# A change to a kernel

A Trainium2 kernel in raw Bass. Each change is traced through the code before it is run; then its result is given, and at the end why.

## The inputs

The reference program's inputs, by name, type and shape:

~~~text
L0_attn_hidden_states: float32 [1, 2048, 256]
L0_attn_in_proj_w: float32 [256, 8512]
L0_attn_conv_w: float32 [4352, 4]
L0_attn_conv_b: float32 [4352]
L0_attn_dt_bias: float32 [64]
L0_attn_A_log: float32 [64]
L0_attn_D_param: float32 [64]
L0_attn_norm_w: float32 [4096]
L0_attn_out_proj_w: float32 [4096, 256]
L0_ffn_lut: float32 [16]
L0_ffn_gate_idx: int32 [688, 256]
L0_ffn_up_idx: int32 [688, 256]
L0_ffn_down_idx: int32 [256, 688]
~~~

## The kernel

This version passes the check below. Parts that the changes do not touch are left out, as marked.

~~~python
from contextlib import ExitStack
import concourse.bass as bass
from concourse import mybir
F32 = mybir.dt.float32
F32R = mybir.dt.float32r
I32 = mybir.dt.int32
ALU = mybir.AluOpType
ACT = mybir.ActivationFunctionType
P = 128
L = 2048
D = 256
KT = D // P
INTER = 688
MT = -(-INTER // P)
LUT = 16
H, HP, N = 64, 64, 128
DI = H * HP
TT = 512
NT = L // TT
CH = P
NC = L // CH
CPT = TT // CH
PAIRS = H // 2
TAPS = 4
EPS = 1e-5
def split_matmul(nc, out, l_hi, l_lo, r_hi, r_lo, start, stop, skip=False):
    nc.tensor.matmul(out, l_hi, r_hi, start=start, stop=False, skip_group_check=skip)
    nc.tensor.matmul(out, l_hi, r_lo, start=False, stop=False, skip_group_check=skip)
    return nc.tensor.matmul(out, l_lo, r_hi, start=False, stop=stop, skip_group_check=skip)
# ... lines 30 to 35 stand in the diff
        self.sg, self.h, self.hi, self.lo = sg, h, hi, lo
        self.gate_done = sem(name + "_gate_done")
        self.up_done = sem(name + "_up_done")
        self.silu_done = sem(name + "_silu_done")
# ... lines 40 to 45 stand in the diff
        T, m = divmod(k, MT)
        if m == 0:
            pe.wait_ge(self.ready, KT * (T + 1))
        for what, b, done in (("gate", k % 2, self.gate_done), ("up", 2 + k % 2, self.up_done)):
            if what == "up" and m == MT - 1:
                break
            if k >= 2:
                pe.wait_ge(self.h_done, k - 1)
            for kt in range(KT):
                cols = slice(T * TT, (T + 1) * TT)
                last = split_matmul(self.nc, self.bank(b), self.w[what + "_hi"][:, kt, m * P:(m + 1) * P],
                                    self.w[what + "_lo"][:, kt, m * P:(m + 1) * P], self.xh[:, kt, cols],
                                    self.xl[:, kt, cols], start=(kt == 0), stop=(kt == KT - 1))
# ... lines 59 to 68 stand in the diff
                                start=(m == 0 and s % 2 == 0), stop=(m == MT - 1), skip=True)
        last.then_inc(self.down_done, 1)
    def scalar_silu(self, act, k):
        act.wait_ge(self.gate_done, k + 1)
        if k >= 2:
            act.wait_ge(self.h_done, k - 1)
        self.nc.scalar.activation(self.sg[:, k % 2, :], self.bank(k % 2), ACT.Silu).then_inc(self.silu_done, 1)
    def scalar_hi(self, act, k):
# ... lines 77 to 84 stand in the diff
        self.nc.gpsimd.tensor_tensor(self.lo[:, k % 3, :], self.h[:, k % 2, :], self.hi[:, k % 3, :].bitcast(F32),
# ... lines 86 to 93 stand in the diff
            return
        dve.wait_ge(self.up_done, ups(k))
        self.nc.vector.tensor_tensor(self.h[:, k % 2, :], self.bank(2 + k % 2), self.sg[:, k % 2, :],
                                     ALU.mult).then_inc(self.h_done, 1)
    def vector_add(self, dve, T):
        dve.wait_ge(self.down_done, MT * (T + 1))
        for b in range(2):
            rows = self.x[:, T * CPT + 2 * b:T * CPT + 2 * b + 2, :]
            last = self.nc.vector.scalar_tensor_tensor(rows, self.bank(4 + b).rearrange("p (s d) -> p s d", s=2), 0.5,
                                                       rows, ALU.mult, ALU.add)
        last.then_inc(self.x_done, 1)
class TileNorm:
    def __init__(self, nc, name, sem, sb, x, xn, xT_hi, xT_lo, banks, ident):
        self.nc, self.x, self.xn, self.hi, self.lo, self.banks, self.ident = nc, x, xn, xT_hi, xT_lo, banks, ident
# ... lines 108 to 113 left out
        self.step = sem(name + "_step")
        self.steps = 0
        self.var_ready = sem(name + "_var_ready")
        self.sd_ready = sem(name + "_sd_ready")
        self.normed = sem(name + "_normed")
        self.turned = sem(name + "_turned")
        self.hi_done = sem(name + "_hi_done")
        self.lo_done = sem(name + "_lo_done")
# ... lines 122 to 142 left out
    def vector_rstd(self, dve, n, first, last):
        nc, c = self.nc, slice(first, last)
# ... lines 145 to 155 left out
    def normalise_of(self, s):
        self.nc.vector.tensor_scalar(self.xn[:, s % CPT, :], self.x[:, s, :], self.mv[:, s, 0:1],
                                     self.rs[:, s:s + 1], ALU.subtract, ALU.mult).then_inc(self.normed, 1)
    def tensor_turn(self, pe, T, banks=None):
# ... lines 160 to 167 left out
    def scalar_hi(self, act, T, banks=None):
        banks = banks or self.banks
        act.wait_ge(self.turned, T + 1)
        for kt in range(KT):
            self.nc.scalar.activation(self.hi[:, kt, T * TT:(T + 1) * TT], banks[kt],
                                      ACT.Copy).then_inc(self.hi_done, 1)
    def vector_lo(self, dve, T, banks=None):
# ... lines 175 to 177 left out
    def lo_of(self, dve, T, kt, banks=None):
        banks = banks or self.banks
        dve.wait_ge(self.hi_done, KT * T + kt + 1)
        self.nc.vector.tensor_tensor(self.lo[:, kt, T * TT:(T + 1) * TT], banks[kt],
                                     self.hi[:, kt, T * TT:(T + 1) * TT].bitcast(F32),
                                     ALU.subtract).then_inc(self.lo_done, 1)
def macaron(nc, x, w_in, conv_w, conv_b, dt_bias, a_log, d_param, norm_w, w_out, lut, gate_idx, up_idx, down_idx, out):
# ... lines 185 to 189 left out
    sem = lambda name: ctx.enter_context(nc.semaphore(name))
# ... lines 191 to 193 left out
    x1_dram = nc.dram_tensor("x1_scratch", (P, NC, D), F32, kind="Internal").ap()
    cum_dram = nc.dram_tensor("cum_scratch", (H, L), F32, kind="Internal").ap()
    e_dram = nc.dram_tensor("e_scratch", (H, L), F32, kind="Internal").ap()
    ffn_w_shapes = {"gate": [P, KT, MT * P], "up": [P, KT, MT * P], "down": [P, MT, D]}
# ... lines 198 to 200 left out
    psum = ctx.enter_context(nc.psum_tensor("psum", [P, 8, TT], F32))
    bank = lambda b: psum[:, b, :]
# ... lines 203 to 215 left out
    idx = {"gate": sb("gate_idx_sb", [P, MT, D], I32), "up": sb("up_idx_sb", [P, MT, D], I32),
           "down": sb("down_idx_sb", [P, KT, MT * P], I32)}
# ... lines 218 to 236 left out
    for n in ("gate_lo", "up_hi", "up_lo"):
        w3[n] = sbu(n + "3", ffn_w_shapes[n[:-3]], F32R)
        sbu(n + "3_rest", [P, L - KT * MT * P], F32)
    for n in ("down_hi", "down_lo"):
# ... lines 241 to 251 left out
    x3 = sbu("x_res3", [P, NC, D], F32)
# ... lines 253 to 257 left out
    picked = sbu("picked", [P, 2, MT * D], F32)
# ... lines 259 to 263 left out
    wo_raw = sb("wo_raw", [P, 2, D], F32)
# ... lines 265 to 268 left out
    wo_hi = sb("wo_hi", [P, GP, D], F32R)
    wo_lo = sb("wo_lo", [P, GP, D], F32R)
# ... lines 271 to 274 left out
    f_h = sb("ffn1_hidden", [P, 2, TT], F32)
    f_hi = sb("ffn1_hidden_hi", [P, 3, TT], F32R)
    f_lo = sb("ffn1_hidden_lo", [P, 3, TT], F32R)
    x_res = sb("x_res1", [P, NC, D], F32)
    xn = sb("xn1", [P, CPT, D], F32)
# ... lines 280 to 287 left out
    ln1 = TileNorm(nc, "ln1", sem, sb, x_res, xn, xT_hi, xT_lo, [bank(6), bank(7)], ident)
    ln2 = TileNorm(nc, "ln2", sem, sb, x_res, xn, xT_hi, xT_lo, [bank(6), bank(7)], ident)
# ... lines 290 to 296 left out
    xn3 = sbu("xn3", [P, CPT, D], F32)
    ln3 = TileNorm(nc, "ln3", sem, sbu, x3, xn3, xT_hi, xT_lo, [bank(6), bank(7)], ident)
    rms_ve, rms_sd, rms_t, rms = [sbu(n, [P, NC], F32) for n in ("rms_ve", "rms_sd", "rms_t", "rms")]
    under.close()
    ffn2 = TickFfn(nc, "ffn2", sem, bank, x3, xT_hi, xT_lo, ln3.lo_done, w3, f3_sg, f3_h, f3_hi, f3_lo)
# ... lines 302 to 307 left out
    xdt = sb("xdt", [P, 2, CPT, 2, HP], F32)
    xend = sb("xend", [P, CPT, 2, HP], F32)
    inner = sb("inner", [P, 2, CPT - 1, 2, HP], F32)
    carry = sb("carry", [P, 2, GP, 2, HP], F32)
# ... lines 312 to 319 left out
    names = ("lut_in pad_done const_done picked_done picked_used w_hi_done w_lo_done spilled "
             "gate_done up_done silu_done h_done f_hi_done f_lo_done down_done x_done x1_out "
# ... lines 322 to 325 left out
    (lut_in, pad_done, const_done, picked_done, picked_used, w_hi_done, w_lo_done, spilled,
     gate_done, up_done, silu_done, h_done, f_hi_done, f_lo_done, down_done, x_done, x1_out,
# ... lines 328 to 330 left out
     cum_ready, end_ready, decays_done, cum_turned, cumT_done) = [sem(n) for n in names.split()]
    x_in = [sem(f"x_in{g}") for g in range(NT)]
    idx_in = {n: sem(n + "_idx_in") for n in ORDER}
    names = ("x_proj x_evac conv_step conv_done xs_done g_proj g_evac sg_done x_turned xdt_done xend_done "
             "states_done scan_step off_done off_scaled relu_done exp_done M_done diag_done v_done hid_done sq_done squares_done "
             "out_done mixed_done xw_hi_done xw_lo_done gw_hi_done gw_lo_done wo_done")
    (x_proj, x_evac, conv_step, conv_done, xs_done, g_proj, g_evac, sg_done, x_turned, xdt_done, xend_done,
     states_done, scan_step, off_done, off_scaled, relu_done, exp_done, M_done, diag_done, v_done, hid_done, sq_done, squares_done,
     out_done, mixed_done, xw_hi_done, xw_lo_done, gw_hi_done, gw_lo_done, wo_done) = [sem("loop_" + n) for n in names.split()]
    cum_in, xw_in, wo_in = [[sem(f"{n}{i}") for i in range(2)] for n in ("cum_in", "xw_in", "wo_in")]
    e_in, gw_in = [sem(f"e_in{i}") for i in range(2)], sem("gw_in")
    x1_in, w_back, rows_out = sem("x1_in"), sem("w_back"), sem("rows_out")
    sums_psum, rms_var, rms_sd_ready, rms_step = sem("sums_psum"), sem("rms_var"), sem("rms_sd_ready"), sem("rms_step")
# ... lines 344 to 349 stand in the diff
    DT_BANKS, Z_BANK = (3, 3, 2, 4), 3
    CUM_BANKS, TOTAL_BANKS, ROW_BANKS = (3, 7), (3, 6), ((3, 2), (6, 7))
    gate_bank = lambda k: 2 * k % 3
    up_bank = lambda k: (2 * k + 1) % 3
    AHEAD = 8
    G_TICKS = (4, 7)
    WO_TICKS = (5, 6, 12, 15)
    X_SLOTS = (5, 7, 7, 9)
    G_SLOTS = (6, 8)
    def dec_psum(n):
        return psum[:, dec_bank[n]:dec_bank[n] + 3, :].rearrange("p b c -> p (b c)")
    def beside(part):
        return w["gate" + part][:, :, (MT - 1) * P + HP:(MT - 1) * P + HP + TAIL]
    def up_tail(part):
        return w["up" + part][:, :, (MT - 1) * P:INTER].bitcast(F32)
    def tile(t):
        return slice(t * TT, (t + 1) * TT)
    def by_chunk(b):
        return bank(b).rearrange("p (c h) -> p c h", h=H)
    def batch(b):
        return slice(b * BC_CH, (b + 1) * BC_CH)
# ... lines 371 to 385 left out
    def rms_chunks(n):
        return slice(0, 3 * CPT) if n == 0 else slice(3 * CPT, NC)
# ... lines 388 to 393 left out
    def per_chunk_head(table, v):
        j, t = at_slot(v)
        p = pair_of(v)
        return table[:, t * CPT:(t + 1) * CPT, 2 * p:2 * p + 2].unsqueeze(3).to_broadcast([P, CPT, 2, HP])
# ... lines 398 to 402 left out
    with nc.Block() as block:
        @block.sync
        def _(sp):
# ... lines 406 to 433 left out
                    sp.wait_ge(xw_lo_done, p - 1)
                sp.dma_start(xw_raw[:, p % 2], w_in_t[:, :, col:col + P]).then_inc(xw_in[p % 2], 16)
            def load_g_weights(q):
                half = GP * P // 2
                if q >= 1:
                    sp.wait_ge(gw_lo_done, q)
                sp.dma_start(gw_raw[:], w_in_t[:, :, q * half:(q + 1) * half]).then_inc(gw_in, 16)
            def load_wo(p):
                if p >= 2:
                    sp.wait_ge(wo_lo_done, p - 1)
                sp.dma_start(wo_raw[:, p % 2], w_out[p * P:(p + 1) * P, :]).then_inc(wo_in[p % 2], 16)
            def spill(i):
                sp.wait_ge(w_hi_done, i + 1)
# ... lines 447 to 452 stand in the diff
                sp.wait_ge(x_done, T + 1)
                sp.dma_start(x1_dram[:, T * CPT:(T + 1) * CPT, :], x_res[:, T * CPT:(T + 1) * CPT, :]).then_inc(x1_out, 16)
            def store_rows(b):
                sp.wait_ge(cumT_done, BATCH * 2 * (b + 1))
                for i in range(BATCH):
                    sp.dma_start(cum_dram[:, tile(b * BATCH + i)], zT[0:H, i, :]).then_inc(cum_out, 16)
                    sp.dma_start(e_dram[:, tile(b * BATCH + i)], eT[0:H, i, :]).then_inc(cum_out, 16)
            def rows_stored(v):
                return 16 * 2 * BATCH * (at_slot(v)[1] // BATCH + 1)
            def load_cum(v):
                head = 2 * pair_of(v)
                if v == 0:
                    sp.wait_ge(down_done, FFN_TICKS)
# ... lines 466 to 473 left out
            def load_e(v):
                head = 2 * pair_of(v)
                sp.wait_ge(off_scaled, nth(v - 2))
                for h in range(2):
                    sp.dma_start(e_row[h * HP:(h + 1) * HP, v % 2, :],
                                 e_dram[head + h:head + h + 1, tile(at_slot(v)[1])].partition_broadcast(HP)
# ... lines 480 to 496 left out
            for s in range(-8, ALL):
# ... lines 498 to 504 left out
                if s < 0 or g == GROUPS - 1:
                    continue
# ... lines 507 to 534 left out
            for part in ("down_hi", "down_lo"):
                sp.dma_start(w3[part][:].bitcast(F32), w_dram[part]).then_inc(w_back, 16)
            for T in range(NT):
                sp.wait_ge(ffn2.x_done, T + 1)
                sp.dma_start(out_rows[:, T * CPT:(T + 1) * CPT, :],
                             x3[:, T * CPT:(T + 1) * CPT, :]).then_inc(rows_out, 16)
            sp.wait_ge(rows_out, 16 * NT)
        @block.scalar
        def _(act):
            def weights_hi(i):
                act.wait_ge(picked_used, (i + 1) * LUT)
                nc.scalar.activation(w[ORDER[i] + "_hi"][:].rearrange("p a b -> p (a b)"), dec_psum(ORDER[i]),
                                     ACT.Copy).then_inc(w_hi_done, 1)
            def ffn_hi(k):
# ... lines 549 to 555 stand in the diff
                    act.wait_ge(h_done, k - 1)
                nc.scalar.activation(f_sg[:, k % 2, :], bank(gate_bank(k)), ACT.Silu).then_inc(silu_done, 1)
            def split_x_hi(p):
                act.wait_ge(xw_in[p % 2], (p // 2 + 1) * 16)
                act.wait_ge(picked_used, len(ORDER) * LUT)
                j = p % GP
                nc.scalar.activation(xw_hi[:, :, j * P:(j + 1) * P], xw_raw[:, p % 2], ACT.Copy).then_inc(xw_hi_done, 1)
            def split_g_hi(q):
                cols = slice(q % 2 * 2 * P, (q % 2 + 1) * 2 * P)
                act.wait_ge(gw_in, (q + 1) * 16)
                act.wait_ge(picked_used, len(ORDER) * LUT)
                nc.scalar.activation(gw_hi[:, :, cols], gw_raw[:], ACT.Copy).then_inc(gw_hi_done, 1)
            def scale_wo(p):
# ... lines 569 to 571 left out
                nc.scalar.activation(wo_raw[:, p % 2, :], wo_raw[:, p % 2, :], ACT.Copy,
                                     scale=norm_sb[:, p:p + 1]).then_inc(wo_done, 1)
                act.wait_ge(wo_done, p + 1)
                nc.scalar.activation(wo_hi[:, p % GP, :], wo_raw[:, p % 2, :], ACT.Copy).then_inc(wo_hi_done, 1)
            def evac_bc(T, banks):
                for bc in range(2):
# ... lines 578 to 583 left out
                    nc.scalar.activation(to, bank(banks[bc]), ACT.Identity, bias=bias_bc[:, bc:bc + 1],
# ... lines 585 to 590 left out
            def evac_B_tok(T, b):
                act.wait_ge(B_turned, T + 1)
                nc.scalar.activation(B_tok[:, T * CPT:(T + 1) * CPT, :], bank(b).rearrange("p (c n) -> p c n", n=N),
                                     ACT.Copy).then_inc(B_tok_done, 1)
# ... lines 595 to 612 left out
            def rows(b):
                for i in range(BATCH):
                    act.wait_ge(cum_turned, b * BATCH + i + 1)
                    nc.scalar.activation(zT[0:H, i, :], psum[0:H, ROW_BANKS[b][i], :], ACT.Copy).then_inc(cumT_done, 1)
                    nc.scalar.activation(eT[0:H, i, :], psum[0:H, ROW_BANKS[b][i], :], ACT.Exp).then_inc(cumT_done, 1)
            def before_hi(k):
                for T in range(NT - 1):
                    if k == MT * (T + 1) + 2:
                        ln2.scalar_sqrt(act, T + 1, T * CPT, (T + 1) * CPT)
                    if k == MT * (T + 1) + 3:
# ... lines 623 to 629 left out
            def after_hi(k):
                if k < GP:
                    split_x_hi(k)
                elif k in G_TICKS:
                    split_g_hi(G_TICKS.index(k))
                elif k in WO_TICKS:
# ... lines 636 to 652 left out
                if k == 23:
                    silu_bc(2)
                    rows(0)
# ... lines 656 to 691 left out
            def evac_g(v, how=ACT.Copy):
                act.wait_ge(g_proj, nth(v))
                act.wait_ge(hid_done, nth(v - 8))
                nc.scalar.activation(sg[:, v % 8, :], bank(G_BANK), how).then_inc(g_evac, 1)
# ... lines 696 to 714 left out
            def evac_x(v):
                act.wait_ge(x_proj, nth(v))
                act.wait_ge(v_done, nth(v - 7))
                nc.scalar.activation(xs[:, v % 7, :], bank(X_BANK + v % 2), ACT.Identity,
# ... lines 719 to 728 left out
            nc.scalar.activation(w_bc_hi[:], w_bc_raw[:], ACT.Copy).then_inc(w_small_hi, 1)
            nc.scalar.activation(w_dt_hi[:, :, 0:H], w_dt_raw[:], ACT.Copy).then_inc(w_small_hi, 1)
# ... lines 731 to 735 left out
            nc.scalar.activation(beside("_hi"), up_tail("_hi"), ACT.Copy).then_inc(tail_done, 1)
            weights_hi(2)
            for k in range(FFN_TICKS):
# ... lines 739 to 745 left out
            for s in range(-8, ALL):
                if s < -5:
                    fill(s)
                    continue
                if s == 0:
                    rows(1)
# ... lines 752 to 759 left out
                elif alive(s + 3):
                    relus(s + 3)
                if alive(s + 8):
                    evac_g(s + 8, ACT.Silu if phase else ACT.Copy)
# ... lines 764 to 774 left out
            ln3.scalar_hi(act, 0, [bank(b) for b in turn_banks(0)])
            rms_sqrt(1)
            for k in range(FFN_TICKS):
                if k >= 1:
                    ffn2.scalar_hi(act, k - 1)
                ffn2.scalar_silu(act, k)
                T = k // MT + 1
                if k % MT == 1 and T < NT:
                    ln3.scalar_sqrt(act, T + 1, T * CPT, (T + 1) * CPT)
                if k % MT == 3 and T < NT:
                    ln3.scalar_hi(act, T)
            ffn2.scalar_hi(act, FFN_TICKS - 1)
        @block.gpsimd
        def _(pool):
            nc.gpsimd.memset(idx["gate"][:, MT - 1, :], -1).then_inc(pad_done, 1)
            nc.gpsimd.memset(idx["up"][:, MT - 1, :], -1).then_inc(pad_done, 1)
            nc.gpsimd.memset(idx["down"][:, :, INTER:], -1).then_inc(pad_done, 1)
            nc.gpsimd.memset(ident[:], 0.0).then_inc(const_done, 1)
            nc.gpsimd.memset(upper[:], 1.0).then_inc(const_done, 1)
            nc.gpsimd.memset(ones[:], 1.0).then_inc(const_done, 1)
            pool.wait_ge(const_done, 3)
            nc.gpsimd.affine_select(out=ident[:], in_=ident[:], compare_op=ALU.not_equal, fill=1.0, base=0,
                                    pattern=[[-1, P]], channel_multiplier=1).then_inc(const_done, 1)
            nc.gpsimd.affine_select(out=upper[:], in_=upper[:], compare_op=ALU.is_ge, fill=0.0, base=0,
                                    pattern=[[1, P]], channel_multiplier=-1).then_inc(const_done, 1)
            nc.gpsimd.memset(w_dt_hi[:].bitcast(F32), 0.0)
            nc.gpsimd.memset(w_dt_lo[:].bitcast(F32), 0.0).then_inc(w_dt_pad, 1)
            pool.wait_ge(w_small_hi, 2)
            pool.wait_ge(w_dt_pad, 1)
            nc.gpsimd.tensor_tensor(w_bc_lo[:], w_bc_raw[:], w_bc_hi[:].bitcast(F32), ALU.subtract).then_inc(w_small_lo, 1)
# ... lines 805 to 810 stand in the diff
                nc.gpsimd.tensor_tensor(f_lo[:, k % 3, :], f_h[:, k % 2, :], f_hi[:, k % 3, :].bitcast(F32),
                                        ALU.subtract).then_inc(f_lo_done, 1)
            def split_x_lo(p):
                j = p % GP
                pool.wait_ge(xw_hi_done, p + 1)
                nc.gpsimd.tensor_tensor(xw_lo[:, :, j * P:(j + 1) * P], xw_raw[:, p % 2],
                                        xw_hi[:, :, j * P:(j + 1) * P].bitcast(F32), ALU.subtract).then_inc(xw_lo_done, 1)
            def split_g_lo(q):
                cols = slice(q % 2 * 2 * P, (q % 2 + 1) * 2 * P)
                pool.wait_ge(gw_hi_done, q + 1)
                nc.gpsimd.tensor_tensor(gw_lo[:, :, cols], gw_raw[:], gw_hi[:, :, cols].bitcast(F32),
                                        ALU.subtract).then_inc(gw_lo_done, 1)
            def sum_halos(v):
                t, pairs, n = v // GP % NT, slice(pair_of(v), pair_of(v) + GP), sums_before(v)
# ... lines 825 to 839 left out
            def split_wo_lo(p):
# ... lines 841 to 843 left out
                nc.gpsimd.tensor_tensor(wo_lo[:, p % GP, :], wo_raw[:, p % 2, :], wo_hi[:, p % GP, :].bitcast(F32),
                                        ALU.subtract).then_inc(wo_lo_done, 1)
            def split_hid(v):
# ... lines 847 to 853 left out
                nc.gpsimd.tensor_tensor(hid_lo[:], hid[:, v % 2, :], hid_hi[:, v % 2, :].bitcast(F32),
                                        ALU.subtract).then_inc(hid_lo_done, 1)
            def split_x(p):
                cols = slice(p % GP * P, (p % GP + 1) * P)
# ... lines 858 to 861 left out
            def split_g(q):
                cols = slice(q % 2 * 2 * P, (q % 2 + 1) * 2 * P)
# ... lines 864 to 867 left out
            def split_wo(p):
                pool.wait_ge(wo_in[p % 2], (p // 2 + 1) * 16)
                nc.gpsimd.tensor_tensor(wo_raw[:, p % 2, :], wo_raw[:, p % 2, :], norm_sb[:, p:p + 1].to_broadcast([P, D]),
# ... lines 871 to 894 left out
            for k in range(1, FFN_TICKS + 1):
# ... lines 896 to 898 left out
                elif k - 1 in G_TICKS:
                    split_g_lo(G_TICKS.index(k - 1))
                elif k - 1 in WO_TICKS:
# ... lines 902 to 904 left out
            for s in range(-8, ALL):
# ... lines 906 to 917 left out
                if s < 0 or g == GROUPS - 1:
                    continue
# ... lines 920 to 926 left out
            for k in range(FFN_TICKS):
                ffn2.pool_lo(pool, k)
        @block.vector
        def _(dve):
# ... lines 931 to 936 left out
                    dve.wait_ge(picked_used, step - 1)
                nc.vector.tensor_scalar(picked[:, step % 2, :], idx[n][:].rearrange("p a b -> p (a b)"), float(k),
                                        lut_sb[:, k:k + 1], ALU.is_equal, ALU.mult).then_inc(picked_done, 1)
            def weights_lo(i, third):
                n = ORDER[i]
                dve.wait_ge(w_hi_done, i + 1)
                c = slice(third * TT, (third + 1) * TT)
                nc.vector.tensor_tensor(w[n + "_lo"][:].rearrange("p a b -> p (a b)")[:, c], dec_psum(n)[:, c],
                                        w[n + "_hi"][:].rearrange("p a b -> p (a b)").bitcast(F32)[:, c],
                                        ALU.subtract).then_inc(w_lo_done, 1)
            def stats1(s):
                if s % CPT == 0:
                    dve.wait_ge(x_in[s // CPT], 16)
# ... lines 950 to 963 stand in the diff
                    rows = x_res[:, T * CPT + 2 * b:T * CPT + 2 * b + 2, :]
                    last = nc.vector.scalar_tensor_tensor(rows, bank(4 + b).rearrange("p (s d) -> p s d", s=2), 0.5, rows,
                                                          ALU.mult, ALU.add)
                last.then_inc(x_done, 1)
            def spread_d():
                dve.wait_ge(chan_in, 64)
                heads = d_rows[:].rearrange("p (k two) -> p k two", two=2)
                for half in range(2):
                    rows = slice(half * HP, (half + 1) * HP)
                    nc.vector.tensor_copy(d_sb[rows, :], heads[rows, :, half]).then_inc(d_done, 1)
            def stats2(T):
                dve.wait_ge(x_done, T + 1)
                ln2.vector_stats(T)
# ... lines 977 to 980 left out
            def taps_bc(T, bc, b):
                at = conv_B[:, T % 2, :] if bc == 0 else CT[:, tile(T)]
                dve.wait_ge(bc_evac, 2 * T + bc + 1)
                for step in range(TAPS - 1):
# ... lines 985 to 988 left out
                    elif T > 0:
# ... lines 990 to 998 left out
            def mask_CB(T, b):
                dve.wait_ge(CB_psum, T + 1)
                nc.vector.tensor_tensor(CB[:, T * CPT:(T + 1) * CPT, :], bank(b).rearrange("p (c i) -> p c i", i=CH),
# ... lines 1002 to 1014 left out
            def dt_plus_one(b):
# ... lines 1016 to 1018 left out
                chain(nc.vector.scalar_tensor_tensor(ez[:], ez1[:], -1.0, ez[:], ALU.add, ALU.subtract))
                chain(nc.vector.tensor_tensor(zmax[:], zmax[:], ez[:], ALU.subtract))
# ... lines 1021 to 1030 left out
            def to_end_arg(b):
                dve.wait_ge(cum_ready, b + 1)
                dve.wait_ge(total_psum, b + 1)
                nc.vector.tensor_tensor(zmax[:], by_chunk(TOTAL_BANKS[b]), CUM[:, batch(b), :],
                                        ALU.subtract).then_inc(end_ready, 1)
# ... lines 1036 to 1038 left out
                if k == 19:
                    dt_sum(0)
                if k == 20:
                    copy_cum(0)
                if k == 21:
                    to_end_arg(0)
            def after_mult(k):
                for T in range(NT - 1):
                    b = MT * (T + 1)
                    if k == b + 1:
                        ffn_add(T)
                        stats2(T)
                    if k == b + 2:
# ... lines 1052 to 1057 stand in the diff
                    taps_bc(0, 0, 6)
                    taps_bc(0, 1, 7)
                if k == 12:
                    mask_CB(0, 7)
                if k == 16:
                    taps_bc(1, 0, 6)
                    taps_bc(1, 1, 7)
                if k == 17:
                    dt_arg(0)
                if k == 18:
                    mask_CB(1, 7)
# ... lines 1069 to 1074 stand in the diff
                    ffn_add(NT - 1)
                    stats2(NT - 1)
                    mask_CB(2, 7)
                    normalise2(NT - 1)
                if s == -7:
                    ln2.vector_lo(dve, NT - 1)
                if s == -5:
                    taps_bc(3, 0, 6)
                if s == -4:
                    dt_arg(1)
                    taps_bc(3, 1, 7)
                if s == -3:
                    dt_plus_one(1)
# ... lines 1088 to 1108 left out
            def times_dt(v):
# ... lines 1110 to 1114 left out
                nc.vector.tensor_tensor(xdt[:, v % 2], psum[:, XT_BANK, :].rearrange("p (c h q) -> p c h q", h=2, q=HP),
                                        per_chunk_head(DT, v), ALU.mult).then_inc(xdt_done, 1)
            def to_chunk_end(v):
# ... lines 1118 to 1121 left out
                nc.vector.tensor_tensor(xend[:, 0:n], psum[:, XT_BANK, 0:n * P].rearrange("p (c h q) -> p c h q", h=2, q=HP),
# ... lines 1123 to 1130 left out
            def scan(v, c):
# ... lines 1132 to 1144 left out
                for h in range(2):
# ... lines 1146 to 1151 left out
                    nc.vector.scalar_tensor_tensor(after, before, scalar_of(CHUNK_DECAY, v, chunk, h),
                                                   psum[:, ST_BANK, c * P + h * HP:c * P + (h + 1) * HP],
                                                   ALU.mult, ALU.add).then_inc(scan_step, 1)
            def scale_off(v):
                dve.wait_ge(off_done, nth(v))
                dve.wait_ge(e_in[v % 2], (v // 2 + 1) * 32)
                cols = slice(CH if at_slot(v)[1] == 0 else 0, TT)
                nc.vector.tensor_tensor(psum[:, Y_BANK, cols], psum[:, Y_BANK, cols], e_row[:, v % 2, cols],
                                        ALU.mult).then_inc(off_scaled, 1)
            def skip_path(v):
# ... lines 1162 to 1166 left out
                nc.vector.scalar_tensor_tensor(hid[:, v % 2, :], xs[:, v % 7, :], d_sb[:, p:p + 1], bank(Y_BANK),
# ... lines 1168 to 1184 left out
            def rms_variance(n):
# ... lines 1186 to 1189 left out
                nc.vector.tensor_scalar(rms_ve[:, c], bank(G_BANK)[:, c], 1.0 / DI, EPS, ALU.mult,
# ... lines 1191 to 1199 left out
            def second_residual(T):
                dve.wait_ge(x1_in, 16)
                dve.wait_ge(mixed_turned, T + 1)
                for s in range(T * CPT, (T + 1) * CPT):
                    half = psum[:, mixed_banks(T)[s % CPT // 2], s % 2 * D:(s % 2 + 1) * D]
# ... lines 1205 to 1216 left out
            for i in range(len(ORDER)):
                for k in range(LUT):
# ... lines 1219 to 1228 left out
                        ln1.normalise_of(k - 6)
                    if i == 1 and 10 <= k < 13:
                        weights_lo(0, k - 10)
                    if i == 1 and 13 <= k < 13 + KT:
                        ln1.lo_of(dve, 0, k - 13)
                    if i == 2 and k in (2, 4, 6):
                        weights_lo(1, k // 2 - 1)
                    if (i, k) == (2, 8):
                        dve.wait_ge(w_lo_done, 6)
                        nc.vector.tensor_copy(beside("_lo"), up_tail("_lo")).then_inc(tail_done, 1)
            for third in range(3):
                weights_lo(2, third)
# ... lines 1241 to 1246 stand in the diff
                    ln1.vector_lo(dve, (k + 1) // 2)
                after_mult(k)
            dve.wait_ge(d_done, 2)
            for s in range(-8, ALL):
                if s == -3:
                    dve.wait_ge(x1_out, 16 * NT)
                    dve.wait_ge(ln2.normed, NC)
                    dve.wait_ge(ln2.turned, NT)
                if s == ALL - 3:
                    rms_variance(0)
                if alive(s + 7):
                    conv_tap(s + 7, 0)
# ... lines 1259 to 1276 left out
                if alive(s + 2):
                    scan(s + 2, 3)
                if alive(s + 2):
                    masked(s + 2)
                    scale_off(s + 2)
                if s == ALL - 2:
                    rms_scale(0)
                    second_residual(0)
                    third_norm(0)
                if s >= 0 and s % GP == GP - 1:
                    add_out(s)
                prep(s)
            rms_variance(1)
# ... lines 1290 to 1295 stand in the diff
                if k % MT == 0 and T < NT:
                    second_residual(T)
                if k == 1:
                    rms_scale(1)
                if k % MT == 2 and T < NT:
# ... lines 1301 to 1306 stand in the diff
            def decode(i, k):
                n = ORDER[i]
                if n == "down" and k == 0:
                    pe.wait_ge(w_lo_done, 3)
                rows, cols = idx[n].shape[1], idx[n].shape[2] // P
                step = i * LUT + k
                pe.wait_ge(picked_done, step + 1)
                for c in range(cols):
                    for r in range(rows):
                        block_at = c * rows + r
                        src = picked[:, step % 2, (r * cols + c) * P:(r * cols + c + 1) * P]
                        last = nc.tensor.matmul(dec_psum(n)[:, block_at * P:(block_at + 1) * P], src, ident[:],
                                                start=(k == 0 and block_at % 4 == 0), stop=(k == LUT - 1),
                                                is_transpose=True, skip_group_check=True)
                last.then_inc(picked_used, 1)
            def turn1(T):
                pe.wait_ge(ln1.lo_done, KT * T)
                ln1.tensor_turn(pe, T)
            def ffn_in(k):
                T, m = divmod(k, MT)
                if k == 0:
                    pe.wait_ge(w_lo_done, 6)
                    pe.wait_ge(tail_done, 2)
                if m == 0:
                    pe.wait_ge(ln1.lo_done, KT * (T + 1))
                for what, b, done in (("gate", gate_bank(k), gate_done), ("up", up_bank(k), up_done)):
                    if what == "up" and m == MT - 1:
                        break
                    if what == "gate" and k >= 2:
                        pe.wait_ge(h_done, k - 1)
                    if what == "up" and k >= 1:
                        pe.wait_ge(silu_done if m > 0 else h_done, k)
                    for kt in range(KT):
                        last = split_matmul(nc, bank(b), w[what + "_hi"][:, kt, m * P:(m + 1) * P],
                                            w[what + "_lo"][:, kt, m * P:(m + 1) * P], xT_hi[:, kt, tile(T)],
                                            xT_lo[:, kt, tile(T)], start=(kt == 0), stop=(kt == KT - 1))
# ... lines 1343 to 1354 stand in the diff
                                        start=(m == 0 and s % 2 == 0), stop=(m == MT - 1), skip=True)
                last.then_inc(down_done, 1)
            def proj_bc(T, banks):
                if T == 0:
                    pe.wait_ge(w_small_lo, 2)
                pe.wait_ge(ln2.lo_done, KT * (T + 1))
                for bc in range(2):
                    for kt in range(KT):
                        last = split_matmul(nc, bank(banks[bc]), w_bc_hi[:, kt, bc * N:(bc + 1) * N],
                                            w_bc_lo[:, kt, bc * N:(bc + 1) * N], xT_hi[:, kt, tile(T)],
                                            xT_lo[:, kt, tile(T)], start=(kt == 0), stop=(kt == KT - 1))
                    last.then_inc(bc_proj, 1)
            def turn_B(T, b):
                pe.wait_ge(bc_ready, 2 * T + 1)
                for c in range(CPT):
                    last = nc.tensor.transpose(bank(b)[:, c * N:(c + 1) * N], conv_B[:, T % 2, c * CH:(c + 1) * CH], ident[:])
                last.then_inc(B_turned, 1)
            def make_CB(T, b):
                pe.wait_ge(bc_ready, 2 * T + 2)
                for c in range(CPT):
                    tok = (T * CPT + c) * CH
                    last = nc.tensor.matmul(bank(b)[:, c * CH:(c + 1) * CH], conv_B[:, T % 2, c * CH:(c + 1) * CH],
                                            CT[:, tok:tok + CH], start=True, stop=True)
                last.then_inc(CB_psum, 1)
            def proj_dt(T):
                pe.wait_ge(ln2.lo_done, KT * (T + 1))
                for kt in range(KT):
                    last = split_matmul(nc, bank(DT_BANKS[T]), w_dt_hi[:, kt, :], w_dt_lo[:, kt, :], xT_hi[:, kt, tile(T)],
                                        xT_lo[:, kt, tile(T)], start=(kt == 0), stop=(kt == KT - 1))
                last.then_inc(dt_proj, 1)
            def turn_z(b):
                pe.wait_ge(zT_done, BATCH * (b + 1))
                for c in range(BC_CH):
                    last = nc.tensor.transpose(bank(Z_BANK)[:, c * H:(c + 1) * H],
                                               zT[0:H, c // CPT, (c % CPT) * CH:(c % CPT + 1) * CH], ident[0:H, 0:H])
                last.then_inc(z_turned, 1)
            def cum_sums(b):
                pe.wait_ge(dA_ready, b + 1)
                nc.tensor.matmul(bank(CUM_BANKS[b]), upper[:], ez[:].rearrange("p c h -> p (c h)"),
                                 start=True, stop=True).then_inc(cum_psum, 1)
            def totals(b):
                if CUM_BANKS[b] == TOTAL_BANKS[b]:
                    pe.wait_ge(cum_ready, b + 1)
                nc.tensor.matmul(bank(TOTAL_BANKS[b]), ones[:], ez[:].rearrange("p c h -> p (c h)"),
# ... lines 1399 to 1429 left out
                if k == 21:
                    pe.wait_ge(B_tok_done, 2)
                    pe.wait_ge(CB_done, 2)
                    ln2.tensor_turn(pe, 2)
                if k == 22:
                    proj_bc(2, (6, 7))
            def after_down(k):
                if k == 19:
                    cum_sums(0)
                if k == 20:
                    totals(0)
                if k == 23:
                    pe.wait_ge(h_done, FFN_TICKS - 1)
# ... lines 1443 to 1451 stand in the diff
                    proj_x(1)
                    pe.wait_ge(B_tok_done, 3)
                    pe.wait_ge(CB_done, 3)
                    ln2.tensor_turn(pe, NT - 1)
                    proj_g(1)
                if s == -6:
                    pe.wait_ge(cumT_done, 2 * BATCH)
                    proj_dt(2)
                    proj_x(2)
                    proj_dt(3)
                    proj_bc(3, (6, 7))
                    proj_g(2)
            def proj(v, to, hi, lo, done):
                j, t = at_slot(v)
                for kt in range(KT):
                    last = split_matmul(nc, to, hi[:, kt, j * P:(j + 1) * P],
# ... lines 1468 to 1470 left out
            def proj_x(v):
                pe.wait_ge(xw_lo_done, pair_of(v) + 1)
                pe.wait_ge(conv_done, nth(v - 2))
                if v < SLOTS:
                    pe.wait_ge(ln2.lo_done, KT * (at_slot(v)[1] + 1))
                proj(v, bank(X_BANK + v % 2), xw_hi, xw_lo, x_proj)
            def proj_g(v):
                pe.wait_ge(gw_lo_done, pair_of(v) // 2 + 1)
                pe.wait_ge(g_evac, nth(v - 1))
                if v < SLOTS:
                    pe.wait_ge(ln2.lo_done, KT * (at_slot(v)[1] + 1))
                proj(v, bank(G_BANK), gw_hi, gw_lo, g_proj)
# ... lines 1483 to 1499 left out
            def off(v):
# ... lines 1501 to 1504 left out
                for c in range(first, CPT):
                    before = inner[:, v % 2, c - 1] if c > 0 else carry[:, t % 2, j]
                    tok = (t * CPT + c) * CH
                    last = nc.tensor.matmul(psum[:, Y_BANK, c * CH:(c + 1) * CH],
                                            before.rearrange("p h q -> p (h q)"), CT[:, tok:tok + CH],
                                            start=(c == first), stop=False, skip_group_check=True)
                last.then_inc(off_done, 1)
            def diag(v):
                pe.wait_ge(M_done, nth(v))
                pe.wait_ge(off_scaled, nth(v))
                for c in range(CPT):
                    for h in range(2):
                        last = nc.tensor.matmul(psum[h * HP:(h + 1) * HP, Y_BANK, c * CH:(c + 1) * CH],
                                                xdt[:, v % 2, c, h, :], M[:, v % 3, h, c * CH:(c + 1) * CH],
                                                start=False, stop=True, skip_group_check=True)
                last.then_inc(diag_done, 1)
            def out_proj(v):
# ... lines 1522 to 1529 left out
                for m in range(KT):
                    cols = slice(m * P, (m + 1) * P)
# ... lines 1532 to 1534 left out
            def sum_squares(t):
# ... lines 1536 to 1538 left out
                for c in range(t * CPT, (t + 1) * CPT):
                    last = nc.tensor.matmul(bank(G_BANK)[:, c:c + 1], squares[:, c * CH:(c + 1) * CH], ones[:, 0:1],
                                            start=True, stop=True)
                last.then_inc(sums_psum, 1)
            def turn_mixed(T):
# ... lines 1544 to 1546 left out
                else:
                    pe.wait_ge(mixed_done, KT * (ALL // GP))
                    if T > 1:
                        pe.wait_ge(ln3.lo_done, KT * T)
                for s in range(T * CPT, (T + 1) * CPT):
                    for m in range(KT):
                        at = s % 2 * D + m * P
# ... lines 1554 to 1562 left out
            for k in range(FFN_TICKS):
# ... lines 1564 to 1570 left out
            ffn_down(FFN_TICKS - 2)
            ffn_down(FFN_TICKS - 1)
            for s in range(-8, ALL):
                if s < -5:
                    fill(s)
                    continue
# ... lines 1577 to 1591 left out
                if alive(s + 8):
                    proj_x(s + 8)
# ... lines 1594 to 1608 left out
            ln3.tensor_turn(pe, 0, [bank(b) for b in turn_banks(0)])
            pe.wait_ge(w_back, 16 * 2 * len(ORDER))
            for k in range(FFN_TICKS):
                ffn2.tensor_in(pe, k)
                T = k // MT + 1
                if k % MT == 0 and T < NT:
                    turn_mixed(T)
                if k % MT == 3 and T < NT:
# ... lines 1617 to 1619 left out
                if k >= 2:
                    ffn2.tensor_down(pe, k - 2)
            ffn2.tensor_down(pe, FFN_TICKS - 2)
            ffn2.tensor_down(pe, FFN_TICKS - 1)
# ... lines 1624 to 1631 left out
def kernel(**inputs):
# ... lines 1633 to 1641 left out
    out = nc.dram_tensor("out_dram", (1, L, D), F32, kind="ExternalOutput").ap()
# ... lines 1643 to 1645 left out
~~~

## The check

Each version is built for the chip and then run in the instruction-level simulator with its race detector on. The run must end, and the outputs must be finite and agree with the reference within bounds. A version can fail by a data race, a semaphore race, a deadlock, NaN or inf, wrong values, a read of memory that it has not written, or a refusal by the build. The simulator fills memory that was never written with NaN and refuses most reads of bytes that still belong to an earlier tile.

## Change 1, to the kernel above

~~~diff
--- before.py
+++ after.py
@@ -30,6 +30,9 @@
 TAIL = INTER - (MT - 1) * P
 def ups(k):
     return k + 1 - (k + 1) // MT
+def stacked_matmul(nc, out, both, w_hi, w_lo):
+    nc.tensor.matmul(out, both, w_hi, start=False, stop=False, skip_group_check=True)
+    return nc.tensor.matmul(out, both, w_lo, start=False, stop=True, skip_group_check=True)
 class TickFfn:
     def __init__(self, nc, name, sem, bank, x, xT_hi, xT_lo, ready, w, sg, h, hi, lo):
         self.nc, self.bank, self.x, self.xh, self.xl, self.ready, self.w = nc, bank, x, xT_hi, xT_lo, ready, w
@@ -40,6 +43,7 @@
         self.h_done = sem(name + "_h_done")
         self.hi_done = sem(name + "_hi_done")
         self.lo_done = sem(name + "_lo_done")
+        self.tail_lo_done = sem(name + "_tail_lo_done")
         self.down_done = sem(name + "_down_done")
         self.x_done = sem(name + "_x_done")
     def tensor_in(self, pe, k):
@@ -59,10 +63,18 @@
             last.then_inc(done, 1)
     def tensor_down(self, pe, k):
         T, m = divmod(k, MT)
-        pe.wait_ge(self.lo_done, k + 1)
+        if m == MT - 1:
+            pe.wait_ge(self.tail_lo_done, T + 1)
+        else:
+            pe.wait_ge(self.lo_done, ups(k))
         if m == 0 and T > 0:
             pe.wait_ge(self.x_done, T)
         for s in range(CPT):
+            if m == MT - 1:
+                last = stacked_matmul(self.nc, self.bank(4 + s // 2)[:, (s % 2) * D:(s % 2 + 1) * D],
+                                      self.hi[:, k % 3, s * P:(s + 1) * P],
+                                      self.w["down_hi"][:, m, :], self.w["down_lo"][:, m, :])
+                continue
             last = split_matmul(self.nc, self.bank(4 + s // 2)[:, (s % 2) * D:(s % 2 + 1) * D],
                                 self.hi[:, k % 3, s * P:(s + 1) * P], self.lo[:, k % 3, s * P:(s + 1) * P],
                                 self.w["down_hi"][:, m, :], self.w["down_lo"][:, m, :],
@@ -77,8 +89,15 @@
         act.wait_ge(self.h_done, k + 1)
         if k >= 3:
             act.wait_ge(self.down_done, k - 2)
-        self.nc.scalar.activation(self.hi[:, k % 3, :], self.h[:, k % 2, :], ACT.Copy).then_inc(self.hi_done, 1)
+        rows = slice(0, HP if k % MT == MT - 1 else P)
+        self.nc.scalar.activation(self.hi[rows, k % 3, :], self.h[rows, k % 2, :], ACT.Copy).then_inc(self.hi_done, 1)
+    def vector_tail_lo(self, dve, k):
+        dve.wait_ge(self.hi_done, k + 1)
+        self.nc.vector.tensor_tensor(self.hi[HP:P, k % 3, :], self.h[0:HP, k % 2, :],
+                                     self.hi[0:HP, k % 3, :].bitcast(F32), ALU.subtract).then_inc(self.tail_lo_done, 1)
     def pool_lo(self, pool, k):
+        if k % MT == MT - 1:
+            return
         pool.wait_ge(self.hi_done, k + 1)
         if k >= 3:
             pool.wait_ge(self.down_done, k - 2)
@@ -86,8 +105,8 @@
                                      ALU.subtract).then_inc(self.lo_done, 1)
     def vector_mult(self, dve, k):
         dve.wait_ge(self.silu_done, k + 1)
-        if k >= 2:
-            dve.wait_ge(self.lo_done, k - 1)
+        if k >= 2 and (k - 2) % MT < MT - 1:
+            dve.wait_ge(self.lo_done, ups(k - 2))
         if k % MT == MT - 1:
             self.nc.vector.tensor_tensor(self.h[0:HP, k % 2, :], self.bank(k % 2)[HP:P], self.sg[0:HP, k % 2, :],
                                          ALU.mult).then_inc(self.h_done, 1)
@@ -344,6 +363,7 @@
     mixed_turned, x2_done = sem("mixed_turned"), sem("x2_done")
     halo_in, halo_step, halo_done = sem("halo_in"), sem("halo_step"), sem("halo_done")
     folded, d_done, tail_done = sem("folded"), sem("d_done"), sem("tail_done")
+    doubled, tail_lo_done = sem("doubled"), sem("tail_lo_done")
     wo_hi_done, wo_lo_done, hid_hi_done, hid_lo_done = [sem(n) for n in ("wo_hi_done", "wo_lo_done", "hid_hi_done", "hid_lo_done")]
     dec_bank = {"gate": 3, "up": 0, "down": 3}
     FFN_TICKS = NT * MT
@@ -447,6 +467,8 @@
                 sp.wait_ge(w_lo_done, 3 * (i + 1))
                 if i == 0:
                     sp.wait_ge(tail_done, 2)
+                if i == 2:
+                    sp.wait_ge(doubled, 1)
                 for part in ("_hi", "_lo"):
                     sp.dma_start(w_dram[ORDER[i] + part], w[ORDER[i] + part][:].bitcast(F32)).then_inc(spilled, 16)
             def store_x1(T):
@@ -549,7 +571,8 @@
                 act.wait_ge(h_done, k + 1)
                 if k >= 3:
                     act.wait_ge(down_done, k - 2)
-                nc.scalar.activation(f_hi[:, k % 3, :], f_h[:, k % 2, :], ACT.Copy).then_inc(f_hi_done, 1)
+                rows = slice(0, HP if k % MT == MT - 1 else P)
+                nc.scalar.activation(f_hi[rows, k % 3, :], f_h[rows, k % 2, :], ACT.Copy).then_inc(f_hi_done, 1)
             def ffn_silu(k):
                 act.wait_ge(gate_done, k + 1)
                 if k >= 2:
@@ -805,6 +828,8 @@
             nc.gpsimd.tensor_tensor(w_dt_lo[:, :, 0:H], w_dt_raw[:], w_dt_hi[:, :, 0:H].bitcast(F32),
                                     ALU.subtract).then_inc(w_small_lo, 1)
             def ffn_lo(k):
+                if k % MT == MT - 1:
+                    return
                 pool.wait_ge(f_hi_done, k + 1)
                 if k >= 3:
                     pool.wait_ge(down_done, k - 2)
@@ -950,14 +975,18 @@
                 ln1.stats_of(s)
             def ffn_mult(k):
                 dve.wait_ge(silu_done, k + 1)
-                if k >= 2:
-                    dve.wait_ge(f_lo_done, k - 1)
+                if k >= 2 and (k - 2) % MT < MT - 1:
+                    dve.wait_ge(f_lo_done, ups(k - 2))
                 if k % MT == MT - 1:
                     nc.vector.tensor_tensor(f_h[0:HP, k % 2, :], bank(gate_bank(k))[HP:P], f_sg[0:HP, k % 2, :],
                                             ALU.mult).then_inc(h_done, 1)
                     return
                 dve.wait_ge(up_done, ups(k))
                 nc.vector.tensor_tensor(f_h[:, k % 2, :], bank(up_bank(k)), f_sg[:, k % 2, :], ALU.mult).then_inc(h_done, 1)
+            def ffn_tail_lo(k):
+                dve.wait_ge(f_hi_done, k + 1)
+                nc.vector.tensor_tensor(f_hi[HP:P, k % 3, :], f_h[0:HP, k % 2, :], f_hi[0:HP, k % 3, :].bitcast(F32),
+                                        ALU.subtract).then_inc(tail_lo_done, 1)
             def ffn_add(T):
                 dve.wait_ge(down_done, MT * (T + 1))
                 for b in range(2):
@@ -1052,6 +1081,10 @@
                         normalise2(T)
                     if k == b + 3:
                         ln2.vector_lo(dve, T)
+                if k == 2:
+                    dve.wait_ge(w_lo_done, 9)
+                    nc.vector.tensor_copy(w["down_hi"][HP:P, MT - 1, :],
+                                          w["down_hi"][0:HP, MT - 1, :].bitcast(F32)).then_inc(doubled, 1)
                 if k == 6:
                     spread_d()
                 if k == 10:
@@ -1069,6 +1102,7 @@
                 if k == 22:
                     taps_bc(2, 0, 6)
                 if k == 23:
+                    ffn_tail_lo(k)
                     taps_bc(2, 1, 7)
             def prep(s):
                 if s == -8:
@@ -1241,6 +1275,8 @@
             for k in range(FFN_TICKS):
                 before_mult(k)
                 ffn_mult(k)
+                if k % MT == 0 and k > 0:
+                    ffn_tail_lo(k - 1)
                 if k in (0, 2, 4):
                     ln1.vector_normalise(dve, k // 2 + 1)
                 if k in (1, 3, 5):
@@ -1290,6 +1326,8 @@
             ln3.vector_lo(dve, 0, [bank(b) for b in turn_banks(0)])
             for k in range(FFN_TICKS):
                 ffn2.vector_mult(dve, k)
+                if k % MT == 0 and k > 0:
+                    ffn2.vector_tail_lo(dve, k - 1)
                 T = k // MT + 1
                 if k % MT == 1 and k > MT:
                     ffn2.vector_add(dve, k // MT - 1)
@@ -1301,6 +1339,7 @@
                     third_norm(T)
                 if k % MT == 4 and T < NT:
                     ln3.vector_lo(dve, T)
+            ffn2.vector_tail_lo(dve, FFN_TICKS - 1)
             ffn2.vector_add(dve, NT - 1)
         @block.tensor
         def _(pe):
@@ -1343,12 +1382,22 @@
                     last.then_inc(done, 1)
             def ffn_down(k):
                 T, m = divmod(k, MT)
-                pe.wait_ge(f_lo_done, k + 1)
+                if m == MT - 1:
+                    pe.wait_ge(tail_lo_done, T + 1)
+                else:
+                    pe.wait_ge(f_lo_done, ups(k))
                 if k == 0:
                     pe.wait_ge(w_lo_done, 9)
                 if m == 0 and T > 0:
                     pe.wait_ge(x_done, T)
+                if k == MT - 1:
+                    pe.wait_ge(doubled, 1)
                 for s in range(CPT):
+                    if m == MT - 1:
+                        last = stacked_matmul(nc, bank(4 + s // 2)[:, (s % 2) * D:(s % 2 + 1) * D],
+                                              f_hi[:, k % 3, s * P:(s + 1) * P], w["down_hi"][:, m, :],
+                                              w["down_lo"][:, m, :])
+                        continue
                     last = split_matmul(nc, bank(4 + s // 2)[:, (s % 2) * D:(s % 2 + 1) * D],
                                         f_hi[:, k % 3, s * P:(s + 1) * P], f_lo[:, k % 3, s * P:(s + 1) * P],
                                         w["down_hi"][:, m, :], w["down_lo"][:, m, :],
@@ -1443,9 +1492,9 @@
                     turn_cum(0)
             def fill(s):
                 if s == -8:
+                    proj_x(0)
                     turn_B(2, 6)
                     make_CB(2, 7)
-                    proj_x(0)
                     pe.wait_ge(x_done, NT)
                     proj_g(0)
                 if s == -7:
~~~

### Trace

1. Hunks in order.
   - `stacked_matmul`: two matmuls on one stationary operand, `start=False`, the second with `stop=True`.
   - `TickFfn`: new semaphore `tail_lo_done`; `tensor_down` takes a separate path for m = 5; `scalar_hi` writes 64 rows on tail ticks; `vector_tail_lo` writes `hi[HP:P]`; `pool_lo` skips tails; `vector_mult` counts with `ups`.
   - New semaphores `doubled` and `tail_lo_done`; `spill(2)` waits `doubled`.
   - The same changes in `ffn_hi`, `ffn_lo`, `ffn_mult`, `ffn_tail_lo` and `ffn_down`.
   - DVE at k = 2 copies `down_hi[0:HP, 5]` to rows 64..127.
   - Tail calls at k = 6, 12, 18 and 23, in both FFNs.
   - `fill(-8)`: `proj_x(0)` moves ahead of `turn_B` and `make_CB`.

2. Algebra. MT = 6 and the tail has 688 - 640 = 48 rows. The old product is hi·Whi + hi·Wlo + lo·Whi. Now `both` holds hi in rows 0..63 and lo in rows 64..127. With `down_hi` doubled, the first matmul gives hi·Whi + lo·Whi. The second gives hi·Wlo plus lo times `down_lo` rows 64..127. Those rows are decoded from indices memset to -1 (`idx["down"][:, :, INTER:]`), which match no k in 0..15, so psum and hi are both 0 and lo is 0. They are computed before the doubling, because the copy waits `w_lo_done` 9. The sum is the old one. Rows 48..63 have zero down weights too, and their h is finite: the gate columns there are padding. F32R output for the lo part matches the old `f_lo` dtype.

3. Does `start=False` on every tail matmul lose the group? m = 5 never carried start; `start=(m == 0 and s % 2 == 0)` opens each bank at m = 0. Bits stay set and the matmuls add. Each s writes its own 256 columns. `last.then_inc(self.down_done, 1)` still sees `last` after `continue`. Intact.

4. Counts. Lo increments skip k = 5, 11, 17, 23. After k = 4 the count is 5 = ups(4); after k = 6 it is 6 = 7 - 1 = ups(6); after k = 22 it is 20 = 23 - 3. `ffn_down` for k = 5 waits tail 1, for 11 waits 2, for 23 waits 4. DVE issues tails 5, 11, 17 at k = 6, 12, 18 and tail 23 last. The numbers agree, and each semaphore has one incrementing engine.

5. h reuse. `ffn_mult(7)` rewrites slot 1, which held h(5), and now waits for no lo. Its readers were act's `ffn_hi(5)` and DVE's `ffn_tail_lo(5)`. The latter runs at k = 6 after `dve.wait_ge(f_hi_done, k + 1)` with value 6, so act's read has ended before the DVE queue proceeds. The tail read is an earlier instruction on the same VectorE queue, which the Trainium skill's PSUM page describes as strict FIFO; this is a write after a read, not the stale read-after-write that the VectorE page warns of. For k = 8, `(6) % 6 = 0` waits ups(6) = 6, correct. k = 13 and 19 repeat k = 7.

6. hi reuse. Tail 5 uses slot 2, last read by `ffn_lo(2)` and `ffn_down(2)`. Act waits `down_done` 3 before hi(5), and DVE's write to rows 64..127 follows `f_hi_done` 6, so it inherits that. The next writer is hi(8), waiting `down_done` 6, which needs `ffn_down(5)`. PE waits only `tail_lo_done`, but DVE incremented it after waiting for act's hi, so both halves are ordered. RAW of h on DVE: `f_hi_done` k + 1 follows `h_done` k + 1.

7. Operand legality. Both tail inputs are SBUF starting at partition 0, same quadrant, so the VectorE quadrant hang condition is absent. Output starts at 64 with 64 rows. The weight copy goes from partition 0 to 64, one input. No PSUM operand appears, hence no bank collision from these.

8. Does a cycle arise at k = 6? DVE: mult(6) needs silu(6) and up(6). PE `ffn_in(6)` needs h_done 5 and 6, available from mult(5). By the ffn2 loop, act does hi(5) and then silu(6); hi(5) needs `down_done` 3, given at PE tick 4. Then tail(5) completes; PE does in(7), then down(5), then in(8). `ffn_add(0)` at k = 7 needs `down_done` 6, which is reached. In ffn2 the printed loop has the same order, and the last tail comes after the loop before `vector_add(NT - 1)`, while act's `scalar_hi(23)` also comes after its loop.

9. Tick 23 in ffn1: `ffn_tail_lo(23)` precedes `taps_bc(2, 1, 7)`. If act waited for those taps (`silu_bc(2)`) before `ffn_hi(23)`, a cycle would stand. `silu_bc(2)` and `rows(0)` sit under `if k == 23` at line 653, apparently in `after_hi`, whose name puts it behind hi; the act loop lines 739 to 745 are left out. Nothing printed closes the cycle.

10. Weight copy. It writes `down_hi[64:128, 5]`. Readers: `weights_lo(2)` finished (w_lo_done 9), PE down(0..4) use other m columns, and PE down(5) waits `doubled`. `spill(2)` waits `doubled` as well, so the stored copy that ffn2 reloads is doubled. Act's write of down_hi is covered by `w_hi_done` 3 on DVE.

11. Can sp's new wait cycle? `doubled` comes at DVE k = 2, needing silu(2). Act probably passes `split_x_hi(0)` and `(1)` before that, which need `xw_in` loads issued by sp. If `spill(2)` stood ahead of those two loads the kernel would hang. The sp order lies in left-out lines. Loads 0 and 1 need no `xw_lo_done` wait, so they can be issued early. This remains open, with no printed fault.

12. `proj_x(0)` moved. Formerly `make_CB(2, 7)` held it behind `bc_ready` 6, after mult(23). Does it now overwrite bank 1 (gate_bank(23) = 46 % 3 = 1) while mult(23) reads? PE ran `ffn_down(23)` first, which waits `tail_lo_done` 4, after `f_hi_done` 24, after `h_done` 24. Banks 0..2 are thus free of FFN readers. `rows(0)` reads banks 3 and 2, guarded at s = -6. X_BANK is not printed; `proj_dt(2)` claims bank 2 in the same fill beside `proj_x(2)`, which suggests X at 0 and 1. Removing the lead of `make_CB` costs no visible wait.

13. Weighing: no printed line shows a fault. The riskiest new access is DVE's write of `f_hi[HP:P, k % 3]`, closed by `dve.wait_ge(f_hi_done, k + 1)` behind act's `down_done` wait. Residual risk is a hang through `spill(2)` or tick 23 in unseen order, then a bank race from the moved projection. The forecast is a pass.

Verdict before the run: it passes the check (chance of passing: 75 in 100).

### Result

The version failed with a data race.

~~~text
RaceCondition: Single-core race (core 0)
WRITE(ffn1_hidden) without proper synchronization with prior op READ(ffn1_hidden) which is DVE instruction #129, but this WRITE is only synchronized with DVE instructions through #128.
Prior Instruction I-7184 : DVE TensorTensor wait:S[f_hi_done]>=6 out=[dt.float32r@ffn1_hidden_hi_set+99328:[[1536, 64], [1, 512]]] in=[dt.float32@ffn1_hidden_set+512:[[1024, 64], [1, 512]], dt.float32@ffn1_hidden_hi_set+1024:[[1536, 64], [1, 512]]] op=AluOpType.subtract  update:S[tail_lo_done]++1
Current Instruction I-7190 : DVE TensorTensor wait:S[up_done]>=7 out=[dt.float32@ffn1_hidden_set+512:[[1024, 128], [1, 512]]] in=[dt.float32@psum_set:[[4096, 128], [1, 512]], dt.float32@ffn1_silu_gate_set+512:[[1024, 128], [1, 512]]] op=AluOpType.mult  update:S[h_done]++1
~~~

## Trying a fix

I-7190 is `ffn_mult(7)`: `up_done` 7 is `ups(7)`, and it writes all 128 rows of slot 1 of `ffn1_hidden`. I-7184 is `ffn_tail_lo(5)`, `f_hi_done` 6, DVE instruction #129, which reads 64 rows of that slot. At k = 7 the test `(k - 2) % MT < MT - 1` is `5 < 5`, so the changed guard drops the wait for the last reader of h(5). That reader moved from Pool to DVE, and its issue before tick 7 is not a completion wait. Step 5 wrongly accepted queue order. The multiply needs `tail_lo_done` 1, then 2 and 3 at k = 13 and 19, which is `k // MT`. Waiting just before the overwrite leaves earlier work free. `vector_mult` has the same slip and takes the same branch.

~~~diff
--- before.py
+++ after.py
@@ -108,4 +108,6 @@
         if k >= 2 and (k - 2) % MT < MT - 1:
             dve.wait_ge(self.lo_done, ups(k - 2))
+        elif k >= 2:
+            dve.wait_ge(self.tail_lo_done, k // MT)
         if k % MT == MT - 1:
             self.nc.vector.tensor_tensor(self.h[0:HP, k % 2, :], self.bank(k % 2)[HP:P], self.sg[0:HP, k % 2, :],
@@ -978,4 +980,6 @@
                 if k >= 2 and (k - 2) % MT < MT - 1:
                     dve.wait_ge(f_lo_done, ups(k - 2))
+                elif k >= 2:
+                    dve.wait_ge(tail_lo_done, k // MT)
                 if k % MT == MT - 1:
                     nc.vector.tensor_tensor(f_h[0:HP, k % 2, :], bank(gate_bank(k))[HP:P], f_sg[0:HP, k % 2, :],
~~~

The new branch runs only at k = 7, 13 and 19 and asks for 1, 2 and 3. Those increments come from tail subtractions issued one tick earlier, so the wait adds no cycle. Both FFNs then complete the read before the slot is overwritten. No space or increment count changes. The remaining risk is a second fault hidden by the first, in left-out waits or around the moved `proj_x(0)`; the printed orders there look closed, so a pass is likely. Chance of passing: 85 in 100.

The patched version passed the check.

The run confirms that the added waits remove the race and that no second fault shows in the simulator; the patched version was not run on a chip. The patch cures the fault that the check reports: each wait names the completion of the last reader of h on a tail tick and gives up no part of the change. It adds order at k = 7, 13 and 19 alone. The `TickFfn` hunk was not tested alone.

## Why change 1 failed

The deciding rule comes from the message: for this race detector, queue order on VectorE does not order a compute instruction's write after an earlier compute instruction's read. A wait on the reader's completion increment does. Before the change, `dve.wait_ge(f_lo_done, k - 1)` supplied that for the Pool reader of the slot.

On a chip only the checker likely objects. The Trainium skill's VectorE page models an instruction as held until all earlier ones finish when its output starts in another quadrant than the last SBUF output. The tail writes from partition 64 and `ffn_mult(7)` from 0, so a held instruction separates them.

The trace in hindsight. Step 5 found the exact pair and closed it wrongly: "an earlier instruction on the same VectorE queue, which the Trainium skill's PSUM page describes as strict FIFO" names an order of issue, and its `dve.wait_ge(f_hi_done, k + 1)` orders act's read before the tail but says nothing of the tail's own completion.

The printed code showed the gap. The change moved the reader of h(5) to DVE and dropped the wait, while `tail_lo_done` was awaited only by PE. The file also waits on its own engine elsewhere, as in `act.wait_ge(wo_done, p + 1)`.

Step 13 therefore ranked the wrong access: the risk was the tail's read of `f_h`, not its write of `f_hi`. Its residual worries, `spill(2)`, tick 23 and the moved `proj_x(0)`, stand unchanged in the patched version, which passed.

To carry over. When a change moves a buffer's reader onto the engine that next overwrites the buffer and drops the old wait, look in raw Bass for a wait, before the overwrite, on that reader's own completion increment or on an increment ordered after it. Queue order alone did not satisfy this race detector, even for a write after a read.
